# A change to a kernel

A Trainium2 kernel in raw Bass. Each change is traced through the code before it is run; then its result is given, and at the end why.

## The inputs

From the reference program:

~~~python
kernel_name = 'mk_conv_preact_d2_conv_nchw512_r2_31fa46'
~~~

The reference program's inputs, by name, type and shape:

~~~text
x: float32 [8, 256, 32, 32]
L0_conv_w_sta: float32 [128, 256, 1, 1]
L0_conv_b_sta: float32 [128]
L0_conv_w_cv1: float32 [256, 512, 1, 1]
L0_conv_b_cv1: float32 [256]
L0_conv_w_cv2: float32 [256, 512, 1, 1]
L0_conv_b_cv2: float32 [256]
L0_conv_w_cvend: float32 [256, 512, 1, 1]
L0_conv_b_cvend: float32 [256]
L0_conv_w_dwh: float32 [512, 1, 1, 3]
L0_conv_b_dwh: float32 [512]
L0_conv_w_dwv: float32 [512, 1, 3, 1]
L0_conv_b_dwv: float32 [512]
L0_conv_w_ddwh: float32 [512, 1, 1, 3]
L0_conv_b_ddwh: float32 [512]
L0_conv_w_ddwv: float32 [512, 1, 3, 1]
L0_conv_b_ddwv: float32 [512]
L0_conv_w_c1: float32 [512, 512, 1, 1]
L0_conv_b_c1: float32 [512]
L1_conv_w1: float32 [256, 256]
L1_conv_w2: float32 [256, 256]
~~~

## The kernel

This version passes the check below. Parts that the changes do not touch are left out, as marked.

~~~python
import concourse.bass as bass
from concourse import mybir
from contextlib import ExitStack
F32 = mybir.dt.float32
F32R = mybir.dt.float32r
ALU = mybir.AluOpType
ACT = mybir.ActivationFunctionType
AX = mybir.AxisListType.X
RMAX = bass.bass_isa.ReduceOp.max
P = 128
B = 8
C = 256
CT = C // P
H = W = 32
N = H * W
HALF = 512
C4 = 512
KT = C4 // P
LEVELS = 3
# ... lines 20 to 24 left out
STAGES = 4
COLUMNS = {"b_sta": 1, "b_cv1": CT, "b_cv2": CT, "b_cvend": CT, "b_c1": KT,
           "taps": STAGES * KT * 3, "b_taps": STAGES * KT}
SPLIT = {"w1": (CT, C), "w2": (CT, C), "cvend": (KT, C), "c1": (KT, C4), "cv2": (KT, C)}
EXP_LN, SILU = "natural_log_exp_and_others", "silu_and_others"
class Signal:
    def __init__(self, sem, per, credit=0):
        self.sem, self.per, self.credit = sem, per, credit
    def at(self, image, k):
        return image * self.per + k + self.credit
class Steps:
    def __init__(self, eng, counted, image, k=0):
        self.eng, self.counted, self.image, self.k = eng, counted, image, k
# ... lines 38 to 40 left out
    def wait(self):
        self.eng.wait_ge(self.counted.sem, self.counted.at(self.image, self.k))
MIX = 7
def wait(eng, sig, image, k):
    eng.wait_ge(sig.sem, sig.at(image, k))
def image2d(ap):
    return ap.rearrange("p (h w) -> p h w", w=W)
class Chain:
    def __init__(self, ctx, nc):
# ... lines 50 to 54 left out
        self.stem = sb("chain_in", [P, N])
        self.wide = sb("wide", [P, LEVELS + 1, H, WP])
# ... lines 57 to 61 left out
        self.work_a = sb("work_a", [P, (H + 2) * W])
        self.work_b = sb("work_b", [P, N])
        self.loaded = counted("loaded", 16)
        self.padded = counted("padded", 1 + LEVELS)
        self.done = counted("done", MIX * LEVELS)
        self.summed = counted("summed", 6 * LEVELS)
        self.averaged = counted("averaged", LEVELS)
        self.borders = ctx.enter_context(nc.semaphore("chain_borders"))
        self.gate = ctx.enter_context(nc.semaphore("chain_gate"))
        self.n_borders = 2 + 2 * LEVELS + 1
# ... lines 72 to 76 left out
    def set_max_borders(self):
        for k in range(LEVELS):
# ... lines 79 to 85 left out
    def pad_next(self, act, i, level):
        wait(act, self.done, i, MIX * level)
# ... lines 88 to 92 left out
    def box_sums_start(self, pool, i, level):
# ... lines 94 to 96 left out
        self.add(own, sa, self.zero[:, :, 0:WP - 2], self.zero[:, :, 1:WP - 1], first=True)
        self.add(own, self.sum_b[:, :, :], sa[:, :, 0:W], sa[:, :, 2:W + 2])
        self.add(own, self.tall_sum[:, 2:H + 2], self.sum_b[:, :, :], self.zero[:, :, 4:WP])
        self.add(own, self.sum_rows(), self.tall_sum[:, 0:H + 2], self.tall_sum[:, 1:H + 3])
    def box_sums_end(self, pool, i, level):
        own = Steps(pool, self.summed, i, 6 * level + 4)
        sv = self.sum_rows()
        self.add(own, self.sum_b[:, :, :], sv[:, 0:H], sv[:, 2:H + 2])
        self.add(own, self.sum_b[:, :, :], self.sum_b[:, :, :], self.tall_sum[:, 4:H + 4])
    def add(self, own, out, in0, in1, first=False):
        if not first:
            own.wait()
        own.did(self.nc.gpsimd.tensor_tensor(out, in0, in1, ALU.add))
# ... lines 110 to 114 left out
    def row_maxima(self, dve, i, level):
        wait(dve, self.padded, i, 1)
        own = Steps(dve, self.done, i, MIX * level)
        mh = self.work_a[:, :].rearrange("p (h w) -> p h w", w=WP - 2)
        m4 = image2d(self.work_b[:, :])
        src = self.wide[:, level]
        self.larger(own, mh, src[:, :, 0:WP - 2], src[:, :, 1:WP - 1], first=True)
        self.larger(own, m4, mh[:, :, 0:W], mh[:, :, 2:W + 2])
        self.larger(own, self.tall[:, 2:H + 2], m4, src[:, :, 4:WP])
    def column_maxima(self, dve, i, level):
        own = Steps(dve, self.done, i, MIX * level + 3)
        mv = self.work_a[:, :].rearrange("p (h w) -> p h w", w=W)
        m4 = image2d(self.work_b[:, :])
# ... lines 128 to 134 left out
    def mixture(self, dve, i, level):
        wait(dve, self.averaged, i, level + 1)
        own = Steps(dve, self.done, i, MIX * level + 6)
        own.wait()
        own.did(self.nc.vector.scalar_tensor_tensor(self.inner(level + 1), image2d(self.work_b[:, :]), T_POOL,
                                                    self.sum_b[:, :, :], ALU.mult, ALU.add))
        own.wait()
class Pooled:
    ORDER = (0, 2, 1, 3)
    def __init__(self, ctx, nc, levels, chain):
        self.nc, self.chain = nc, chain
        self.second = ctx.enter_context(nc.sbuf_tensor("pooled", [P, N], F32))
        self.shared = ctx.enter_context(nc.sbuf_tensor("q_all", [P, KT, N], F32R))
# ... lines 148 to 154 left out
    def load_second(self, sp, i):
        sp.dma_start(self.second[:, :], self.levels[i, :, 2]).then_inc(self.second_in.sem, 16)
    def load_others(self, sp, i):
        sp.dma_start(self.shared[:, 2:4].bitcast(F32), self.levels[i, :, 1:LEVELS + 1:2]).then_inc(self.others_in.sem, 16)
# ... lines 159 to 176 left out
def phase_a(nc, x, w, consts, keep, levels, rmc, box, chain, pooled):
    with ExitStack() as ctx:
# ... lines 179 to 182 left out
        x_all = sb("x_all", [P, B, CT, N])
        xn = sb("xn", [P, 2, CT, N])
        w_sta = sb("w_sta", [P, CT, P])
        box_raw = sb("box_raw", [P, 8 * W])
        stem = (pooled.second, chain.work_b)
# ... lines 188 to 198 left out
        ps = ctx.enter_context(nc.psum_tensor("ps_a", [P, 2, N], F32))
# ... lines 200 to 226 left out
        def _(sp):
            for i in range(B):
                sp.dma_start(x_all[:, i], x_v[i]).then_inc(x_in[i], 16)
            sp.dma_start(box_raw[:, :], consts["box"]).then_inc(box_in, 16)
            sp.dma_start(keep["cv1"][:, :, :], rows("cv1")).then_inc(weights_in, 16)
            sp.wait_ge(xn_done, 3 * CT)
            for k in SPLIT:
                sp.dma_start(raw[k], rows(k)).then_inc(weights_in, 16)
            def store(n, u):
                sp.wait_ge(stem_done, n + 3)
                sp.dma_start(levels[n], stem[u][:, :]).then_inc(stored[u], 16)
            store(0, 0)
            store(1, 1)
            sp.wait_ge(stored[0], 16)
            sp.dma_start(chain.stem[:, :], levels[0]).then_inc(chain.loaded.sem, 16)
            with sp.Fori(1, B // 2) as pair:
# ... lines 243 to 245 left out
        def _(act):
            loads = [(keep["group"][:, :], consts["group"]), (w_sta[:, :, :], rows("sta")),
                     (keep["columns"][:, :], w["columns"]), (keep["ident"][:, :], consts["ident"])]
            for dst, src in loads:
                act.dma_start(dst, src).then_inc(sta_in, 16)
# ... lines 251 to 297 left out
        def _(pool):
# ... lines 299 to 311 left out
            low_parts(("w1", "w2"))
# ... lines 313 to 316 left out
        def _(dve):
# ... lines 318 to 323 left out
            def deviations(g):
# ... lines 325 to 333 left out
                nc.vector.tensor_tensor(dev[:, part], dev[:, part], dev[:, part], ALU.mult).then_inc(dev_done, 1)
                dve.wait_ge(dev_done, 3 * g + 2)
                nc.vector.tensor_tensor(spread[:, part], dev[:, part], mv[:, part, 1], ALU.add).then_inc(dev_done, 1)
                dve.wait_ge(var_done, g + 1)
                nc.vector.tensor_scalar(spread[:, part], ps_var[:, part], 1e-5, None, ALU.add).then_inc(eps_done, 1)
            def shifts(g):
                part = of_group(g)
                dve.wait_ge(rstd_done, g + 2)
                nc.vector.scalar_tensor_tensor(shift[:, part], ps_mean[:, part], -1.0, rstd[:, part], ALU.mult, ALU.mult).then_inc(shift_done, 1)
                dve.wait_ge(shift_done, g + 1)
            def normalise(n):
                u = n % 2
                dve.wait_ge(sta_done, n + 1)
                for t in range(CT):
                    at = n * CT + t
                    nc.vector.tensor_scalar(xn[:, u, t], x_all[:, n, t], rstd[:, at:at + 1], shift[:, at:at + 1],
                                            ALU.mult, ALU.add).then_inc(xn_done, 1)
# ... lines 351 to 377 left out
def phase_b(nc, keep, levels, rmc, box, chain, pooled):
    with ExitStack() as ctx:
# ... lines 380 to 383 left out
        y_in = sb("y_in", [P, 2, N])
        e = sb("e", [P, 2, N])
        ey = sb("ey", [P, 2, N])
        e_hi = sb("e_hi", [P, 2, N], F32R)
        e_lo = sb("e_lo", [P, 2, N], F32R)
        ey_hi = sb("ey_hi", [P, 2, N], F32R)
        ey_lo = sb("ey_lo", [P, 2, N], F32R)
        r = sb("r", [P, 2, N])
        newton = sb("newton", [P, 2, N])
        y_out = sb("y_out", [P, 2, N])
# ... lines 394 to 397 left out
        ps_t = ctx.enter_context(nc.psum_tensor("ps_t", [P, 2, N], F32))
        ps_e = ctx.enter_context(nc.psum_tensor("ps_e", [P, N], F32))
        ps_ey = ctx.enter_context(nc.psum_tensor("ps_ey", [P, N], F32))
# ... lines 401 to 411 left out
        def images(eng, head, step, tail, unroll_final=False):
            def level_of(level, final):
# ... lines 414 to 419 left out
                else:
                    one(0, 0, 0)
                    with eng.Fori(0, B // 2 - 2) as h:
# ... lines 423 to 427 left out
            with eng.Fori(0, LEVELS - 1) as level:
                level_of(level, False)
            level_of(LEVELS - 1, True)
        @block.sync
        def _(sp):
            def load(q, u):
                n = q * 2 + u
                sp.wait_ge(turned, n + 1)
                sp.wait_ge(stored[u], q * 16 + 16)
                sp.dma_start(y_in[:, u], levels[n]).then_inc(loaded[u], 16)
            def store(q, u):
                n = q * 2 + u
                sp.wait_ge(y_done, n + 3)
                sp.dma_start(levels[n + B], y_out[:, u]).then_inc(stored[u], 16)
            def head(level, final):
                for u in range(2):
                    load(level * (B // 2) + 1, u)
                if final:
                    pooled.load_second(sp, 0)
            def step(level, q, h, u, m, behind, ahead, final):
                if m is None or m < (B - 4 if final else B - 2):
                    load(q + 2, u)
                if final and m == 3:
                    sp.wait_ge(stored[0], 16 * ((B // 2) * LEVELS + 1))
                    pooled.load_others(sp, 0)
# ... lines 453 to 456 left out
            images(sp, head, step, lambda level, q, final: store(q - 1, 1), unroll_final=True)
        @block.tensor
        def _(pe):
            def turn(q, u):
# ... lines 461 to 463 left out
                for k in range(N // P):
                    last = nc.tensor.transpose(ps_t[:, u, k * P:(k + 1) * P], y_in[:, u, k * P:(k + 1) * P], keep["ident"][:, :])
                last.then_inc(turned, 1)
            def box_sum(out, hi, lo, lo_ready):
                rows, bank = P // W, HALF // W
                started = set()
                for part in (hi, lo):
                    if part is lo:
                        pe.wait_ge(*lo_ready)
                    for k in range(N // P):
                        first, end = max(rows * k - 2, 0), min(rows * k + rows + 2, H)
                        for b in range(first // bank, (end - 1) // bank + 1):
                            r0, r1 = max(first, b * bank), min(end, (b + 1) * bank)
                            c0 = (r0 - (rows * k - 2)) * W
                            last = nc.tensor.matmul(out[:, r0 * W:r1 * W], part[:, k * P:(k + 1) * P],
                                                    box[:, c0:c0 + (r1 - r0) * W], start=(b not in started),
                                                    stop=(part is lo and k == N // P - 1), skip_group_check=True)
                            started.add(b)
# ... lines 482 to 571 left out
        def _(dve):
            def product(q, u):
# ... lines 574 to 576 left out
                nc.vector.tensor_tensor(ey[:, u], ps_t[:, u], e[:, u], ALU.mult).then_inc(ey_done, 1)
            def residual(q, u):
# ... lines 579 to 581 left out
                nc.vector.scalar_tensor_tensor(newton[:, u], ps_e[:, :], 1e-6, r[:, u], ALU.add, ALU.mult).then_inc(newton_done, 1)
            def improve(q, u):
                n = q * 2 + u
                dve.wait_ge(newton_done, n * 2 + 3)
                nc.vector.scalar_tensor_tensor(newton[:, u], newton[:, u], 2.0, r[:, u], ALU.subtract, ALU.mult).then_inc(newton_done, 1)
            def divide(q, u):
# ... lines 588 to 591 left out
                nc.vector.scalar_tensor_tensor(y_out[:, u], newton[:, u], -1.0, ps_ey[:, :], ALU.mult, ALU.mult).then_inc(y_done, 1)
            def maximum(q, h, u):
                dve.wait_ge(y_done, q * 2 + u + 3)
                nc.vector.reduce_max(rmc[:, bass.ds(h * 2 + u, 1)], y_out[:, u], AX).then_inc(col_max_done, 1)
            def head(level, final):
                dve.wait_ge(col_max_done, level * B + 1)
                nc.vector.reduce_max(tile_max[:, :], rmc[:, :], AX).then_inc(tile_max_done, 1)
                product(level * (B // 2), 0)
                chain.row_maxima(dve, 0, level)
            def step(level, q, h, u, m, behind, ahead, final):
                residual(q, u)
                if ahead:
                    product(q + u, 1 - u)
                if behind:
                    divide(q - 1 + u, 1 - u)
                improve(q, u)
                if m == 0:
                    chain.column_maxima(dve, 0, level)
                if behind and not final:
                    maximum(q - 1 + u, h - 1 + u, 1 - u)
                if m == B - 3:
                    chain.mixture(dve, 0, level)
            def tail(level, q, final):
                divide(q - 1, 1)
                if not final:
                    maximum(q - 1, B // 2 - 1, 1)
            dve.sem_inc(ey_done, 2)
            dve.sem_inc(newton_done, 2)
            dve.sem_inc(y_done, 2)
            dve.sem_inc(col_max_done, 1)
            images(dve, head, step, tail)
def kept_tensors(ctx, nc):
    shapes = {"ident": [P, P], "group": [P, P], "cv1": [P, KT, C],
              "columns": [P, sum(COLUMNS.values())], "minus_half": [P, B * CT]}
    keep = {k: ctx.enter_context(nc.sbuf_tensor("k_" + k, v, F32)) for k, v in shapes.items()}
    at = 0
    for k, n in COLUMNS.items():
        keep[k] = keep["columns"][:, at:at + n]
        at += n
    keep["taps"] = keep["taps"].rearrange("p (s t k) -> p s t k", s=STAGES, t=KT)
    keep["b_taps"] = keep["b_taps"].rearrange("p (s t) -> p s t", s=STAGES)
    for k, (tiles, cols) in SPLIT.items():
        for part in ("_hi", "_lo"):
            keep[k + part] = ctx.enter_context(nc.sbuf_tensor("k_" + k + part, [P, tiles, cols], F32R))
    return keep
def constants():
    import numpy as np
    ident = np.eye(P, dtype=np.float32)
    group = np.kron(np.eye(P // GROUP), np.full((GROUP, GROUP), 1.0 / GROUP)).astype(np.float32)
    near_x = np.abs(np.arange(W)[:, None] - np.arange(W)[None, :]) <= 2
    near_r = np.abs(np.arange(P // W)[:, None] + 2 - np.arange(8)[None, :]) <= 2
    return {"ident": ident, "group": group, "box": np.kron(near_r, near_x).astype(np.float32)}
def columns(inputs):
    import numpy as np
    def tiles(a):
        return a.reshape(-1, P).T
    cols = [tiles(inputs["L0_conv_b_" + k]) for k in ("sta", "cv1", "cv2", "cvend", "c1")]
    names = ("dwh", "dwv", "ddwh", "ddwv")
# ... lines 650 to 656 stand in the diff
        def sb(name, shape, dt=F32):
            return ctx.enter_context(nc.sbuf_tensor(name, shape, dt))
        def signal(name, per, credit=0):
            return Signal(ctx.enter_context(nc.semaphore("c_" + name)), per, credit)
        y = sb("y", [P, KT, N])
        a = sb("a", [P, KT, N])
        x1 = sb("x1", [P, CT, N])
        f_all = sb("f_all", [P, KT, N], F32R)
        q_all = pooled.shared
        pooled.other = f_all
        v_all = sb("v_all", [P, KT, N], F32R)
        pt_all = sb("pt_all", [P, KT, N], F32R)
        f_hi, f_lo = f_all[:, 0:CT], f_all[:, CT:KT]
        q_hi, q_lo = q_all[:, 0:CT], q_all[:, CT:KT]
        v_hi, v_lo = (v_all[:, k:k + CT].rearrange("p t (m c) -> p (t m) c", c=C) for k in (0, CT))
        pt_hi, pt_lo = pt_all[:, 0:2], pt_all[:, 2:4]
        a_hi, a_lo, y_hi, y_lo = f_all, q_all, v_all, pt_all
        prob = chain.stem
        mixed = sb("mixed", [P, 2, C])
        minus_max = sb("c_minus_max", [P, TILES])
        row_sum = sb("row_sum", [P, TILES])
        row_inv = sb("row_inv", [P, TILES])
        stats = sb("c_stats", [P, CT, 2, 6])
        mv = sb("c_mv", [P, CT, 2])
        gmean = sb("gmean", [P, CT])
        dev = sb("c_dev", [P, CT])
        spread = sb("c_spread", [P, CT])
        rstd = sb("c_rstd", [P, CT])
        shift = sb("c_shift", [P, CT])
        slots = [ctx.enter_context(nc.psum_tensor(f"slot{n}", [P, N], F32)) for n in range(3)]
        ps_o = ctx.enter_context(nc.psum_tensor("ps_o", [P, HALF], F32))
        ps_ot = ctx.enter_context(nc.psum_tensor("ps_ot", [P, HALF], F32))
        x_loaded = signal("x_loaded", 16)
        stored = signal("stored", 16)
        cv = signal("cv", 2 * CT)
        y_ready = signal("y_ready", KT)
        taps_centre = signal("taps_centre", KT * STAGES)
        taps = signal("taps", 2 * KT * STAGES)
        a_hi_done = signal("a_hi", KT)
        a_lo_done = signal("a_lo", KT)
        c1 = signal("c1", KT)
        gated = signal("gated", KT)
        y_hi_done = signal("y_hi", KT)
        y_lo_done = signal("y_lo", KT)
        cvend = signal("cvend", CT)
        ended = signal("ended", CT)
        added = signal("added", CT)
        bn = signal("bn", 4 + CT)
        group_mean = signal("group_mean", 1)
        group_var = signal("group_var", 1)
        norm = signal("norm", 6)
        rstd_done = signal("rstd", 1)
        f_done = signal("f", CT)
        f_hi_done = signal("f_hi", CT)
        f_lo_done = signal("f_lo", CT)
        qv = signal("qv", 4)
        qv_hi = signal("qv_hi", 4)
        qv_lo = signal("qv_lo", 4)
        scores = signal("scores", TILES)
        maxed = signal("maxed", TILES)
        prob_done = signal("prob", TILES)
        turned = signal("turned", TILES, credit=TILES)
        pt_hi_done = signal("pt_hi", TILES)
        pt_lo_done = signal("pt_lo", TILES)
        pv = signal("pv", TILES)
        inverse = signal("inverse", TILES)
        mixed_done = signal("mixed", TILES)
        back = signal("back", TILES)
        result = signal("result", TILES)
        stats_gate = ctx.enter_context(nc.semaphore("c_gate"))
        block = ctx.enter_context(nc.Block())
        x_v = x.rearrange("b (t p) h w -> b p t (h w)", p=P)
        out_v = out.rearrange("b (t p) h w -> b p t (h w)", p=P)
        def steps(eng, step):
            step(0, True, False, True)
            with eng.Fori(1, B - 1) as i:
                step(i, True, True, True)
            step(B - 1, True, True, False)
            step(B, False, True, False)
        def slot_uses(conv, attn):
            uses = [("cv", k) for k in range(2 * CT)] if conv else []
            if attn:
                uses += [("qv", k) for k in range(4)] + [("s", 0)]
                for t in range(TILES):
                    uses += [("s", t + 1)] * (t + 1 < TILES) + [("t", t)]
            return uses + ([("c1", k) for k in range(KT)] + [("ce", k) for k in range(CT)] if conv else [])
        def slot_plan(conv, attn):
            first = 1 if attn else 0
# ... lines 745 to 761 stand in the diff
        def wait_before(eng, i, n, attn):
            c, s = schedule(attn)[n]
            if s:
# ... lines 765 to 772 stand in the diff
                sp.dma_start(chain.stem[:, :], levels[i]).then_inc(chain.loaded.sem, 16)
            def step(i, conv, attn, chained):
                if chained:
                    wait(sp, chain.padded, i, 2)
                    if attn:
                        wait(sp, turned, i - 2, TILES)
                    load_chain(i + 1)
                    wait(sp, pooled.lo_done, i, 2)
                    pooled.load_second(sp, i + 1)
                if attn:
# ... lines 783 to 790 stand in the diff
                    wait(sp, c1, i, KT)
                    pooled.load_others(sp, i + 1)
            for u in range(2):
                sp.wait_ge(pooled.stored[u], 16 * (B // 2) * (LEVELS + 1))
            steps(sp, step)
        @block.gpsimd
        def _(pool):
            def inputs_lo(i, n):
                k = ORDER[n]
                wait(pool, a_hi_done, i, n + 1)
                nc.gpsimd.tensor_tensor(a_lo[:, k], a[:, k], a_hi[:, k].bitcast(F32), ALU.subtract).then_inc(a_lo_done.sem, 1)
            def box_sums(i, level):
                chain.box_sums_start(pool, i, level)
                chain.box_sums_end(pool, i, level)
            def step(i, conv, attn, chained):
                if attn:
                    wait(pool, norm, i - 1, 4)
                    nc.gpsimd.tensor_tensor(rstd[:, :], spread[:, :], keep["minus_half"][:, 0:CT], ALU.pow).then_inc(rstd_done.sem, 1)
                if attn and conv:
                    for t in range(CT):
                        wait(pool, f_hi_done, i - 1, t + 1)
                        nc.gpsimd.tensor_tensor(f_lo[:, t], a[:, t], f_hi[:, t].bitcast(F32), ALU.subtract).then_inc(f_lo_done.sem, 1)
                if chained:
                    wait(pool, chain.done, i, MIX * LEVELS)
                if chained and attn:
                    box_sums(i + 1, 0)
                if conv:
                    for n in range(KT):
                        inputs_lo(i, n)
                        if not attn and n == 0:
                            chain.box_sums_start(pool, i + 1, 0)
                        if not attn and n == 1:
                            chain.box_sums_end(pool, i + 1, 0)
                if chained:
                    box_sums(i + 1, 1)
                    box_sums(i + 1, 2)
            steps(pool, step)
        @block.tensor
        def _(pe):
            def released(use, i, own):
                kind, k = use
                image = i if own else i - 1
                return {"cv": (y_ready, image, k + 1), "c1": (gated, image, k + 1), "ce": (ended, image, k + 1),
                        "qv": (qv_lo, i - 1, k + 1), "s": (prob_done, i - 1, k + 1), "t": (pt_lo_done, i - 1, k + 1)}[kind]
            def step(i, conv, attn, chained):
                uses, slots_of = slot_uses(conv, attn), slot_plan(conv, attn)
                def claim(kind, k):
                    n = uses.index((kind, k))
                    if n >= 3:
                        wait(pe, *released(uses[n - 3], i, True))
                    elif attn:
                        wait(pe, *released(slot_uses(True, False)[n - 3], i, False))
                    return slots_of[kind, k]
                def cv1(m, between=None):
                    slot = claim("cv", CT + m)
                    for h in range(2):
                        for k in range(KT):
                            if m == 0 and h == 0 and k:
                                wait(pe, chain.done, i, MIX * k)
# ... lines 850 to 852 left out
                        if h == 0 and between:
                            between()
# ... lines 855 to 878 left out
                def c1_alone():
                    ms = range(KT - 1)
                    slot = [claim("c1", m) for m in ms]
                    for n, k in enumerate(ORDER):
                        for part, (name, inputs, done) in enumerate((("c1_hi", a_hi, a_hi_done), ("c1_lo", a_hi, a_hi_done),
                                                                     ("c1_hi", a_lo, a_lo_done))):
                            wait(pe, done, i, n + 1)
# ... lines 886 to 908 left out
                def turn(t):
                    wait(pe, prob_done, i - 1, t + 1)
                    slot = claim("t", t)
                    for m in range(N // P):
                        last = nc.tensor.transpose(slot[:, cols(m)], prob[:, cols(m)], keep["ident"][:, :])
                    last.then_inc(turned.sem, 1)
                def mix(t):
# ... lines 916 to 919 left out
                    split_product(ps_o[:, 0:C], [(pt_hi[:, t % 2, cols(m)], pt_lo[:, t % 2, cols(m)], v_hi[:, m], v_lo[:, m])
                                                 for m in range(N // P)]).then_inc(pv.sem, 1)
# ... lines 922 to 936 left out
                if conv:
                    cv2(0)
                    cv2(1)
                    wait(pe, chain.padded, i, 1)
                    cv1(0, between=means if attn else None)
                elif attn:
                    means()
                if attn:
                    variances()
                if conv:
                    cv1(1)
                if attn:
                    wait(pe, f_hi_done, i - 1, CT)
                    for m in range(CT):
                        slot = claim("qv", m)
                        for h in range(2):
                            hs = slice(h * HALF, (h + 1) * HALF)
                            last = split_product(slot[:, hs], [(keep["w1_hi"][:, k, cols(m)], keep["w1_lo"][:, k, cols(m)],
                                                                f_hi[:, k, hs], f_lo[:, k, hs]) for k in range(CT)],
                                                 lo_ready=lambda: wait(pe, f_lo_done, i - 1, CT))
                        last.then_inc(qv.sem, 1)
                    for half in range(2):
                        slot = claim("qv", 2 + half)
                        for m in range(4):
                            px = cols(4 * half + m)
                            last = split_product(slot[:, m * C:(m + 1) * C], [(f_hi[:, k, px], f_lo[:, k, px], keep["w2_hi"][:, k],
                                                                              keep["w2_lo"][:, k]) for k in range(CT)])
                        last.then_inc(qv.sem, 1)
                    score(0)
                    for t in range(TILES):
                        if t + 1 < TILES:
                            score(t + 1)
                        if t > 1:
                            turn_back(t - 2)
                        if t and t + 1 < TILES:
                            mix(t - 1)
                        turn(t)
                    for t in range(TILES - 2, TILES):
                        mix(t)
                    turn_back(TILES - 2)
                    turn_back(TILES - 1)
                if conv:
                    if not attn:
                        c1_alone()
                    for m in range(0 if attn else KT - 1, KT):
                        product_split("c1", m, "c1", tiles_of(a_hi), tiles_of(a_lo), c1, ORDER, when(a_hi_done), when(a_lo_done))
                    for m in range(CT):
                        product_split("ce", m, "cvend", tiles_of(y_hi), tiles_of(y_lo), cvend, range(KT), when(y_hi_done), when(y_lo_done))
            pe.sem_inc(turned.sem, TILES)
            steps(pe, step)
        @block.scalar
        def _(act):
            def step(i, conv, attn, chained):
                def silu_cv(k):
                    c = ORDER[k]
                    wait(act, cv, i, k + 1)
                    bias = keep["b_cv1"][:, c:c + 1] if c < CT else keep["b_cv2"][:, c - CT:c - CT + 1]
                    nc.scalar.activation(y[:, c], slots_of["cv", k][:, :], ACT.Silu, bias=bias).then_inc(y_ready.sem, 1)
# ... lines 995 to 1001 stand in the diff
                def exponent(t):
                    wait(act, maxed, i - 1, t + 1)
                    if t:
                        wait(act, turned, i - 1, t)
                    elif chained:
                        wait(act, chain.padded, i + 1, 2)
                    nc.scalar.activation(prob[:, :], slots_of["s", t][:, :], ACT.Exp, bias=minus_max[:, t:t + 1],
                                         accum_out=row_sum[:, t:t + 1]).then_inc(prob_done.sem, 1)
                def turned_hi(t):
                    wait(act, turned, i - 1, t + 1)
                    nc.scalar.copy(pt_hi[:, t % 2], slots_of["t", t][:, :]).then_inc(pt_hi_done.sem, 1)
                def inputs_hi(n):
                    wait(act, taps, i, finished(n, STAGES - 1, attn))
                    nc.scalar.copy(a_hi[:, ORDER[n]], a[:, ORDER[n]]).then_inc(a_hi_done.sem, 1)
                def gated_hi(m):
                    wait(act, gated, i, m + 1)
                    nc.scalar.copy(y_hi[:, m], y[:, m]).then_inc(y_hi_done.sem, 1)
                def scale_mixed(t):
                    wait(act, pv, i - 1, t + 1)
                    wait(act, inverse, i - 1, t + 1)
                    nc.scalar.activation(mixed[:, t % 2], ps_o[:, 0:C], ACT.Copy, scale=row_inv[:, t:t + 1]).then_inc(mixed_done.sem, 1)
                slots_of = slot_plan(conv, attn)
                if conv and not attn:
                    for n, (c, s) in enumerate(schedule(attn)):
                        if s == 0:
                            silu_cv(c)
                        centre_tap(n)
                        if (c, s) == (KT - 1, 0):
                            chain.pad_first(act, i + 1)
# ... lines 1031 to 1038 stand in the diff
                        nc.scalar.activation(a[:, t], x1[:, t], ACT.Identity, scale=rstd[:, t:t + 1],
# ... lines 1040 to 1048 stand in the diff
                        src = slots_of["qv", k][:, :]
                        if k < 2:
# ... lines 1051 to 1056 stand in the diff
                if attn:
                    if conv:
                        centre_tap(BEFORE)
                    for t in range(TILES):
                        if t > 1:
                            scale_mixed(t - 2)
                        if t:
                            turned_hi(t - 1)
                        exponent(t)
                        if t == TILES - 1:
                            turned_hi(t)
                        if conv and BEFORE + t + 1 < KT * STAGES:
                            centre_tap(BEFORE + t + 1)
                    if conv:
                        inputs_hi(0)
                        inputs_hi(1)
                    scale_mixed(TILES - 2)
                    if conv:
                        inputs_hi(2)
                    scale_mixed(TILES - 1)
                if conv:
                    inputs_hi(KT - 1)
                if chained:
                    chain.average(act, i + 1, 0)
                    chain.pad_next(act, i + 1, 1)
                if conv:
                    for m in range(KT - 1):
                        gated_hi(m)
                if chained:
                    chain.average(act, i + 1, 1)
                if conv:
                    gated_hi(KT - 1)
                if chained:
                    chain.pad_next(act, i + 1, 2)
                    wait(act, c1, i, KT)
                    pooled.split_hi(act, i + 1, 0)
                    pooled.split_hi(act, i + 1, 1)
                if conv:
                    for m in range(CT):
                        wait(act, cvend, i, m + 1)
                        nc.scalar.activation(a[:, m], slots_of["ce", m][:, :], ACT.Silu, bias=keep["b_cvend"][:, m:m + 1]).then_inc(ended.sem, 1)
                        if chained and m == 0:
                            pooled.split_hi(act, i + 1, 2)
                            pooled.split_hi(act, i + 1, 3)
                if chained:
                    chain.average(act, i + 1, LEVELS - 1)
            for n in range(KT):
                pooled.split_hi(act, 0, n)
            steps(act, step)
        @block.vector
        def _(dve):
# ... lines 1108 to 1117 stand in the diff
                    for k, tap in ((0, 0), (1, 2)):
                        if tap == 0:
                            far, near = slice(d, W), slice(0, W - d)
                        else:
                            far, near = slice(0, W - d), slice(d, W)
                        o, u = (dst[:, :, far], src[:, :, near]) if s % 2 == 0 else (dst[:, far], src[:, near])
                        if k:
                            wait(dve, taps, i, 2 * n + 1)
                        nc.vector.scalar_tensor_tensor(o, u, keep["taps"][:, s, c, tap:tap + 1], o, ALU.mult, ALU.add).then_inc(taps.sem, 1)
                def turned_lo(t):
                    wait(dve, pt_hi_done, i - 1, t + 1)
                    nc.vector.tensor_tensor(pt_lo[:, t % 2], slots_of["t", t][:, :], pt_hi[:, t % 2].bitcast(F32),
                                            ALU.subtract).then_inc(pt_lo_done.sem, 1)
                def maximum(t):
                    wait(dve, scores, i - 1, t + 1)
                    nc.vector.tensor_reduce(minus_max[:, t:t + 1], slots_of["s", t][:, :], AX, ALU.max, negate=True).then_inc(maxed.sem, 1)
                def invert(t):
                    wait(dve, prob_done, i - 1, t + 1)
                    nc.vector.reciprocal(row_inv[:, t:t + 1], row_sum[:, t:t + 1]).then_inc(inverse.sem, 1)
                def add_attention(t):
                    wait(dve, back, i - 1, t + 1)
                    part = x1[:, :, t * P:(t + 1) * P]
                    nc.vector.tensor_tensor(part, ps_ot[:, 0:C].rearrange("p (d n) -> p d n", d=CT), part, ALU.add).then_inc(result.sem, 1)
                def gate(m):
                    wait(dve, c1, i, m + 1)
                    nc.vector.scalar_tensor_tensor(y[:, m], slots_of["c1", m][:, :], keep["b_c1"][:, m:m + 1], y[:, m],
                                                   ALU.add, ALU.mult).then_inc(gated.sem, 1)
                def gated_lo(m):
                    wait(dve, y_hi_done, i, m + 1)
                    nc.vector.tensor_tensor(y_lo[:, m], y[:, m], y_hi[:, m].bitcast(F32), ALU.subtract).then_inc(y_lo_done.sem, 1)
                def add_l0(m):
                    wait(dve, x_loaded, i, 16)
                    wait(dve, ended, i, m + 1)
                    nc.vector.tensor_tensor(x1[:, m], a[:, m], x1[:, m], ALU.add).then_inc(added.sem, 1)
                    wait(dve, added, i, m + 1)
                    for h in range(2):
                        nc.vector.bn_stats(stats[:, m, h, :], x1[:, m, h * HALF:(h + 1) * HALF]).then_inc(bn.sem, 1)
                slots_of = slot_plan(conv, attn)
                before = iter(range(BEFORE if attn else KT * STAGES))
                if attn:
                    small = Steps(dve, norm, i - 1)
                    wait(dve, group_mean, i - 1, 1)
                    small.did(nc.vector.tensor_tensor(dev[:, :], mv[:, :, 0], ps_o[:, 0:CT], ALU.subtract))
                    small.wait()
                    small.did(nc.vector.tensor_tensor(dev[:, :], dev[:, :], dev[:, :], ALU.mult))
                    small.wait()
                    small.did(nc.vector.tensor_tensor(spread[:, :], dev[:, :], mv[:, :, 1], ALU.add))
                if conv:
                    outer_taps(next(before))
                if attn:
                    wait(dve, group_var, i - 1, 1)
                    small.did(nc.vector.tensor_scalar(spread[:, :], ps_ot[:, 0:CT], 1e-5, None, ALU.add))
                    small.did(nc.vector.tensor_scalar(gmean[:, :], ps_o[:, 0:CT], -1.0, None, ALU.mult))
                    small.wait()
                    wait(dve, rstd_done, i - 1, 1)
                    small.did(nc.vector.tensor_tensor(shift[:, :], gmean[:, :], rstd[:, :], ALU.mult))
                if conv:
                    outer_taps(next(before))
                if not conv:
                    for t in range(CT):
                        wait(dve, f_hi_done, i - 1, t + 1)
                        nc.vector.tensor_tensor(f_lo[:, t], a[:, t], f_hi[:, t].bitcast(F32), ALU.subtract).then_inc(f_lo_done.sem, 1)
# ... lines 1180 to 1186 stand in the diff
                        if conv and k == 2:
                            outer_taps(next(before))
                        wait(dve, qv_hi, i - 1, k + 1)
                        src = slots_of["qv", k][:, :]
                        if k < 2:
                            nc.vector.scalar_tensor_tensor(q_lo[:, k], src, C ** -0.5, q_hi[:, k].bitcast(F32),
                                                           ALU.mult, ALU.subtract).then_inc(qv_lo.sem, 1)
                        else:
# ... lines 1195 to 1200 stand in the diff
                        if conv:
                            outer_taps(BEFORE + t)
                        if t + 1 < TILES:
                            maximum(t + 1)
                        invert(t)
                        if t > 1:
                            add_attention(t - 2)
                    turned_lo(TILES - 1)
                    for n in range(BEFORE + TILES, KT * STAGES if conv else 0):
                        outer_taps(n)
                if chained:
                    wait(dve, taps, i, 2 * KT * STAGES)
                    chain.row_maxima(dve, i + 1, 0)
                if attn:
                    add_attention(TILES - 2)
                if chained:
                    chain.column_maxima(dve, i + 1, 0)
                if attn:
                    add_attention(TILES - 1)
                if chained:
                    chain.mixture(dve, i + 1, 0)
                if conv:
                    gate(0)
                if chained:
                    chain.row_maxima(dve, i + 1, 1)
                if conv:
                    gate(1)
                    gated_lo(0)
                if chained:
                    chain.column_maxima(dve, i + 1, 1)
                if conv:
                    gate(2)
                    gated_lo(1)
                    gate(3)
                if chained:
                    chain.mixture(dve, i + 1, 1)
                if conv:
                    gated_lo(2)
                    gated_lo(3)
                if chained:
                    pooled.split_lo(dve, i + 1, 0)
                    pooled.split_lo(dve, i + 1, 1)
                    chain.row_maxima(dve, i + 1, 2)
                    pooled.split_lo(dve, i + 1, 2)
                    pooled.split_lo(dve, i + 1, 3)
                if conv:
                    add_l0(0)
                if chained:
                    chain.column_maxima(dve, i + 1, 2)
                    chain.mixture(dve, i + 1, 2)
                if conv:
                    add_l0(1)
                    wait(dve, bn, i, 4)
                    dve.sem_inc(stats_gate, 1)
                    for m in range(CT):
                        nc.vector.bn_aggr(mv[:, m, :], stats[:, m].rearrange("p h s -> p (h s)")).then_inc(bn.sem, 1)
# ... lines 1257 to 1261 left out
        keep = kept_tensors(ctx, nc)
        chain = Chain(ctx, nc)
# ... lines 1264 to 1270 left out
def kernel(**inputs):
# ... lines 1272 to 1278 left out
    for k in ("w1", "w2"):
# ... lines 1280 to 1283 left out
    levels = nc.dram_tensor("levels", ((LEVELS + 1) * B, P, N), F32, kind="Internal").ap()
# ... lines 1285 to 1291 left out
~~~

## The check

Each version is built for the chip and then run in the instruction-level simulator with its race detector on. The run must end, and the outputs must be finite and agree with the reference within bounds. A version can fail by a data race, a semaphore race, a deadlock, NaN or inf, wrong values, a read of memory that it has not written, or a refusal by the build. The simulator fills memory that was never written with NaN and refuses most reads of bytes that still belong to an earlier tile.

## Change 1, to the kernel above

~~~diff
--- before.py
+++ after.py
@@ -650,7 +650,7 @@
     cols += [inputs["L0_conv_w_" + k].reshape(KT, P, 3).transpose(1, 0, 2).reshape(P, -1) for k in names]
     cols += [tiles(inputs["L0_conv_b_" + k]) for k in names]
     return np.ascontiguousarray(np.concatenate(cols, axis=1))
-BEFORE, TILES = 7, N // P
+BEFORE, TILES = 8, N // P
 ORDER = (2, 3, 0, 1)
 def phase_c(nc, x, out, keep, levels, chain, pooled):
     with ExitStack() as ctx:
@@ -745,17 +745,14 @@
             return {use: slots[(first + n) % 3] for n, use in enumerate(slot_uses(conv, attn))}
         def schedule(attn):
             if attn:
-                return [(c, s) for c in range(KT) for s in range(STAGES)]
+                return [(c + u, s) for c in range(0, KT, 2) for s in range(STAGES) for u in range(2)]
             return [(0, 0), (0, 1), (1, 0), (0, 2), (1, 1), (0, 3), (1, 2), (2, 0),
                     (1, 3), (2, 1), (3, 0), (2, 2), (3, 1), (2, 3), (3, 2), (3, 3)]
         def stage(n, attn):
             c, s = schedule(attn)[n]
-            if attn or c % 2 == 0:
-                w0, w1 = chain.work_a[:, 0:N], chain.work_b[:, :]
-            else:
-                w0, w1 = x1[:, 0], x1[:, 1]
+            between = chain.work_b[:, :] if c % 2 else chain.work_a[:, 0:N]
             c = ORDER[c]
-            src, dst = ((y[:, c], w0), (w0, w1), (w1, w0), (w0, a[:, c]))[s]
+            src, dst = ((y[:, c], between), (between, a[:, c]), (a[:, c], between), (between, a[:, c]))[s]
             return c, s, src, dst
         def finished(c, s, attn):
             return 2 * schedule(attn).index((c, s)) + 2
@@ -765,8 +762,8 @@
                 wait(eng, taps, i, finished(c, s - 1, attn))
             else:
                 wait(eng, y_ready, i, c + 1)
-                if c > (0 if attn else 1):
-                    wait(eng, taps, i, finished(c - (1 if attn else 2), STAGES - 1, attn))
+                if c > 1:
+                    wait(eng, taps, i, finished(c - 2, STAGES - 1, attn))
         @block.sync
         def _(sp):
             def load_chain(i):
@@ -783,8 +780,6 @@
                     wait(sp, result, i - 1, TILES)
                     sp.dma_start(out_v[i - 1], x1[:, :, :]).then_inc(stored.sem, 16)
                     wait(sp, stored, i - 1, 16)
-                if conv and not attn:
-                    wait(sp, taps, i, 2 * KT * STAGES)
                 if conv:
                     sp.dma_start(x1[:, :, :], x_v[i]).then_inc(x_loaded.sem, 16)
                 if chained:
@@ -995,7 +990,7 @@
                 def centre_tap(n):
                     c, s, src, dst = stage(n, attn)
                     wait_before(act, i, n, attn)
-                    if attn and n == 2 * STAGES + 3:
+                    if attn and schedule(attn)[n] == (2, 1):
                         wait(act, f_lo_done, i - 1, CT)
                     nc.scalar.activation(dst, src, ACT.Identity, scale=keep["taps"][:, s, c, 1:2],
                                          bias=keep["b_taps"][:, s, c:c + 1]).then_inc(taps_centre.sem, 1)
@@ -1031,8 +1026,10 @@
                         if s == STAGES - 1 and c:
                             inputs_hi(c - 1)
                 elif conv:
-                    silu_cv(0)
-                    silu_cv(1)
+                    for n in range(CT):
+                        silu_cv(n)
+                    for n in range(3):
+                        centre_tap(n)
                 if attn:
                     for t in range(CT):
                         wait(act, norm, i - 1, 6)
@@ -1040,9 +1037,13 @@
                                              bias=shift[:, t:t + 1]).then_inc(f_done.sem, 1)
                         wait(act, f_done, i - 1, t + 1)
                         nc.scalar.copy(f_hi[:, t], a[:, t]).then_inc(f_hi_done.sem, 1)
+                        if conv:
+                            centre_tap(3 + t)
                 if conv and attn:
                     silu_cv(2)
+                    centre_tap(5)
                     silu_cv(3)
+                    centre_tap(6)
                 if attn:
                     for k in range(4):
                         wait(act, qv, i - 1, k + 1)
@@ -1051,6 +1052,8 @@
                             nc.scalar.activation(q_hi[:, k], src, ACT.Copy, scale=C ** -0.5).then_inc(qv_hi.sem, 1)
                         else:
                             nc.scalar.copy(v_all[:, k - 2], src).then_inc(qv_hi.sem, 1)
+                        if conv and k == 1 and BEFORE == 8:
+                            centre_tap(7)
                 if chained and attn:
                     wait(act, cv, i, 2 * CT)
                     chain.pad_first(act, i + 1)
@@ -1108,10 +1111,6 @@
             def step(i, conv, attn, chained):
                 def outer_taps(n):
                     c, s, src, dst = stage(n, attn)
-                    if attn and n < BEFORE:
-                        wait_before(dve, i, n, attn)
-                        nc.vector.tensor_scalar(dst, src, keep["taps"][:, s, c, 1:2], keep["b_taps"][:, s, c:c + 1],
-                                                ALU.mult, ALU.add).then_inc(taps_centre.sem, 1)
                     wait(dve, taps_centre, i, n + 1)
                     src, dst = image2d(src), image2d(dst)
                     d = 1 if s < 2 else 2
@@ -1180,7 +1179,7 @@
                 if conv:
                     for n in before:
                         outer_taps(n)
-                        if attn and n == BEFORE - 2:
+                        if attn and n == 5:
                             break
                 if attn:
                     for k in range(4):
@@ -1195,6 +1194,8 @@
                             nc.vector.tensor_tensor(v_all[:, CT + k - 2], src, v_all[:, k - 2].bitcast(F32),
                                                     ALU.subtract).then_inc(qv_lo.sem, 1)
                     maximum(0)
+                    if conv and BEFORE == 8:
+                        outer_taps(7)
                     for t in range(TILES):
                         if t:
                             turned_lo(t - 1)
~~~

### Trace

1. Hunks, in order.
 - `BEFORE` goes 7 to 8.
 - `schedule(True)` becomes 16 entries in channel pairs: (0,0),(1,0),(0,1),(1,1),(0,2),(1,2),(0,3),(1,3),(2,0),(3,0),...
 - `stage` scratch is now `chain.work_a` for even c and `chain.work_b` for odd c, with `a[:, c]` as the other buffer. `x1` is no longer scratch.
 - `wait_before` has c > 1 wait on channel c-2.
 - The sync queue loses its image-0 `taps` wait before loading `x1`.
 - The `f_lo_done` wait moves to entry (2,1).
 - The scalar queue gains `centre_tap` 0..6 in attention steps, its `centre_tap(7)` moves up to k == 1, and the vector queue loses its own centre taps.
 - The break point becomes n == 5, and `outer_taps(7)` comes after `maximum(0)`.

2. Do the indices cover all 16 stages? On the vector queue, `before = iter(range(8))` gives 0 and 1 through `next`, then 2..5 in the loop until the break, then 6 at k == 2. The explicit `outer_taps(7)` follows, and `BEFORE + t` gives 8..15. The trailing `range(16, 16)` is empty. On the scalar queue: 0,1,2, then 3 and 4 through `3 + t`, 5, 6, 7 at k == 1, 8, then 9..15. Both orders are 0..15, so `wait(dve, taps_centre, i, n + 1)` counts match.

3. Can the queues deadlock? `centre_tap(2)` is (0,1) and waits `taps` 2, from `outer_taps(0)`. That follows norm counts 1..3, which need `group_mean`; PE supplies it after `cv2` and inside `cv1(0)`, whose `chain.done` waits are met by the preceding vector step. `centre_tap(3)` is (1,1) and waits `taps` 4, from `outer_taps(1)`, placed after norm 6. `centre_tap(7)` is (1,3) and waits `taps` 12, from `outer_taps(5)`, which precedes the qv loop. `outer_taps(6)` before k == 2 needs tap 6, issued before the scalar qv loop. In the tile loop, scalar trip t issues tap 9+t. Trip 1 issues 10 = (2,1), waiting `taps` 18 from `outer_taps(8)` in vector trip 0. The last, 15 = (3,3), at t = 6, needs `outer_taps(13)` in vector trip 5. No cycle appears.

4. Is `a` free for intermediate results? c = 0,1 map to `a[:,2]`, `a[:,3]`. Their last readers are image i-1's `inputs_hi` and the Pool's `inputs_lo`, both before c1, hence before image i's cv. c = 2,3 map to `a[:,0]`, `a[:,1]`, which hold f. First writes are (2,1) and (3,1). `schedule(attn)[n] == (2, 1)` waits `f_lo_done` CT, which follows both f_hi copies. Closed.

5. Is scratch reuse inside one image ordered? (2,0) overwrites `work_a` after `finished(0, 3) = 14`, and (3,0) overwrites `work_b` after 16. For image 0, (2,0) is n = 7 while (0,3) is n = 5, and (3,0) is n = 10 while (1,3) is n = 8; both waited counts come from earlier entries. That closes too.

6. Does the removed sync wait matter? It protected `x1` while `stage` used it as scratch in image 0. The new `stage` never names `x1`, so nothing remains to protect.

7. What orders the first scratch writes in an attention step against the chain? Formerly entries n < 7 were written by the vector engine, the same queue that runs the chain. Now scalar writes `work_a` in `centre_tap(0)` = (0,0), and `work_b` in `centre_tap(1)` = (1,0). Their complete waits are in `wait_before`: s is 0, so only `wait(eng, y_ready, i, c + 1)`, and c > 1 is false.

8. The other side is the end of vector step i-1: `split_lo` 0..3, `add_l0(0)`, then `chain.column_maxima(dve, i, 2)` using `work_a` and `work_b`, then `chain.mixture(dve, i, 2)` reading `image2d(self.work_b[:, :])`. Completion of those is `chain.done` 21 for image i. Question: does `y_ready` i, counts 1 and 2, imply that value?

9. Follow `y_ready`. It comes from scalar's own `silu_cv(0)` and `silu_cv(1)`, which wait `cv` 1 and 2, from PE's `cv2(0)` and `cv2(1)`. The slot claims there: n = 0 takes `slot_uses(True, False)[-3]` = ("c1",3), so `gated` i-1 count 4; n = 1 takes ("ce",0), so `ended` i-1 count 1. Gates precede the level-2 maxima on the vector queue, and `ended` is scalar's. The body of `cv2` is left out; its operands are pooled splits, and even the final `split_lo(dve, i, 3)` precedes `column_maxima` level 2. No printed line gives it the chain's end.

10. Does scalar reach it in another way? Its last action in step i-1 is `chain.average(act, i, 2)`, which feeds the mixture: `wait(dve, self.averaged, i, level + 1)`. So the average precedes `mixture` 2 and cannot follow it. The PE waits naming the chain's end are in `cv1(0)`, `wait(pe, chain.done, i, MIX * k)` with k = 3, reaching scalar only through `silu_cv(2)`, after tap 4. The `norm` 6 wait also follows the mixture, but comes after `centre_tap(2)`. Hence taps 3 onward are ordered, while 0 and 1 are not.

11. Concrete trip, i = 1: the vector queue may still be in level-2 `column_maxima` or `mixture` for chain 1, held after `add_l0(0)`. Scalar, done with average 2, takes cv 1 and 2 and writes `work_a`, then `work_b`. The Trainium skill says the engines have their own instruction streams and are ordered only through semaphores. The same holds at i = 2 through 7. `cv2`'s matmuls make an actual overlap less likely, but they provide no ordering edge.

12. Remaining places: the scalar Identity activations use SBUF operands with [P,1] scale and bias, a legal form already used. `work_a[:, 0:N]` fits its 34*32 columns.

13. Weighing: indices, counts, `a` and `x1` hold. The unordered pair is scalar `centre_tap(1)` writing `work_b` against vector `mixture` level 2 reading it, with `centre_tap(0)` on `work_a` against `column_maxima`. The forecast is a data race, first met at image 1. The residual doubt is the unseen body of `cv2` and whether the detector flags pairs separated only by timing.

Verdict before the run: it fails with a data race (chance of passing: 13 in 100).

### Result

The version failed with a data race.

~~~text
RaceCondition: Single-core race (core 0)
WRITE(work_a) without proper synchronization with prior op READ(work_a) which is DVE instruction #296, but this WRITE is only synchronized with DVE instructions through #291.
Prior Instruction I-5907 : DVE TensorTensor wait:S[chain_done]>=39 out=[dt.float32@work_b_set:[[1024, 128], [1, 1024]]] in=[dt.float32@work_a_set:[[1088, 128], [1, 1024]], dt.float32@work_a_set+64:[[1088, 128], [1, 1024]]] op=AluOpType.max  update:S[chain_done]++1
Current Instruction I-5252 : ACT Activation wait:S[c_y_ready]>=R[Activation_tmp_5243] out=[dt.float32@work_a_set:[[1088, 128], [1, 1024]]] in=[dt.float32@y_set+2048:[[4096, 128], [1, 1024]], dt.float32@k_columns_set+61:[[75, 128], [1, 1]], dt.float32@k_columns_set+18:[[75, 128], [1, 1]], 0] func=ActivationFunctionType.Identity  update:S[c_taps_centre]++1
~~~

## Trying a fix

Steps 7 to 11 found this fault: the ACT write of work_a, waiting only on c_y_ready, is centre_tap(0). The DVE read, waiting chain_done>=39, is image 1's level-2 column_maxima. A chain.done wait before the first tap supplies the order, and covers work_b too.

~~~diff
--- before.py
+++ after.py
@@ -1029,4 +1029,5 @@
                     for n in range(CT):
                         silu_cv(n)
+                    wait(act, chain.done, i, MIX * LEVELS)
                     for n in range(3):
                         centre_tap(n)
~~~

Count 21 of image i includes the level-2 mixture, so both scratch tiles are free before the scalar queue writes them. The chain's end needs average 2, which that queue has already issued, so no cycle forms. The next chain's increments follow taps 32 of image i, hence follow this wait. The remaining risk is a second race in the interleaved stages, or one resting on left-out lines, that this message hid. Chance of passing: 86 in 100.

The patched version passed the check.

The pass confirms that the added order clears the reported race and that no deadlock or further fault showed in the simulator; the patched version was not run on a chip. The patch cures the fault. It gives up the overlap of `centre_tap(0)` on `work_a` with the level-2 `mixture`, which reads only `work_b` and `sum_b`. The same wait could stand inside `centre_tap`, for `attn` and n == 0.

## Why change 1 failed

Before the change, vector itself wrote entries n < 7 of an attention step, after `mixture`, which ends in `own.wait()`. The rule that decides the case is in the message and in the Trainium skill's architecture page: engines run in parallel, ordered only by semaphores, and unsynchronised access to the same memory is a real hazard. A chip could thus corrupt the maxima where the two overlap; not run.

The trace in hindsight. The forecast was right. Steps 7 to 9, and what step 10 finds for taps 0 and 1, decided it, and step 13 lists the reported pair second. The pair it put first, `work_b` against `mixture`, is not shown by the message but has the same missing wait, and the patched version covers it.

Step 10 is false in "reaching scalar only through `silu_cv(2)`": `means` runs as `between` after the `chain.done` waits of h = 0, and vector's `group_mean` wait leads to scalar's `norm` 6 wait, before `silu_cv(2)`. Its "taps 3 onward are ordered" omits tap 2, which waits `taps` 2 from `outer_taps(0)`, after the mixture.

Step 9 rested on the left-out body of `cv2`; the result settles that it gave no sufficient order, and that the detector flags the pair.

To carry over. When a stage that first overwrites shared scratch moves from the engine that last used it to another engine, check that the new writer's waits reach the last use, here `chain.done` at `MIX * LEVELS`; the old engine's own order and its `own.wait()` no longer serve.
